# A change to a kernel

A Trainium2 kernel in Tile. Each change is traced through the code before it is run; then its result is given, and at the end why.

## The inputs

The reference program's inputs, by name, type and shape:

~~~text
L0_attn_hidden_states: float32 [16, 256, 128]
L0_attn_Wq: float32 [128, 128]
L0_attn_Wk: float32 [128, 128]
L0_attn_Wv: float32 [128, 128]
L0_attn_conv_q: float32 [128, 4]
L0_attn_conv_k: float32 [128, 4]
L0_attn_conv_v: float32 [128, 4]
L0_attn_Wb: float32 [4, 128]
L0_attn_Wmix: float32 [4, 128]
L0_attn_norm_w: float32 [32]
L0_attn_Wo: float32 [128, 128]
L0_ffn_Wq: float32 [128, 128]
L0_ffn_bq: float32 [128]
L0_ffn_Wk: float32 [128, 128]
L0_ffn_bk: float32 [128]
L0_ffn_Wv: float32 [128, 128]
L0_ffn_bv: float32 [128]
L0_ffn_Wo: float32 [128, 128]
L0_ffn_bo: float32 [128]
L0_ffn_gW: float32 [128, 8]
L0_ffn_gb: float32 [8]
L0_ffn_W1: float32 [8, 128, 256]
L0_ffn_b1: float32 [8, 256]
L0_ffn_W2: float32 [8, 256, 128]
L0_ffn_b2: float32 [8, 128]
L0_ffn_ln1_g: float32 [128]
L0_ffn_ln1_b: float32 [128]
L0_ffn_ln2_g: float32 [128]
L0_ffn_ln2_b: float32 [128]
L1_attn_w_in: float32 [128, 512]
L1_attn_conv_w: float32 [256, 1, 4]
L1_attn_conv_b: float32 [256]
L1_attn_w_B: float32 [256, 16]
L1_attn_w_C: float32 [16, 256]
L1_attn_w_out: float32 [256, 128]
L1_ffn_Wg: float32 [8, 128]
L1_ffn_W1: float32 [8, 256, 128]
L1_ffn_W2: float32 [8, 128, 256]
L1_ffn_W3: float32 [8, 256, 128]
L2_attn_w1: float32 [128, 128]
L2_attn_w2: float32 [128, 128]
L2_attn_v: float32 [128, 1]
L2_ffn_centroids: float32 [8, 128]
L2_ffn_ln_g: float32 [128]
L2_ffn_ln_b: float32 [128]
L2_ffn_w1: float32 [8, 128, 512]
L2_ffn_b1: float32 [8, 512]
L2_ffn_w2: float32 [8, 512, 128]
L2_ffn_b2: float32 [8, 128]
L3_attn_pos_embed: float32 [4, 256, 128]
L3_attn_W_Q: float32 [16, 128, 64]
L3_attn_b_Q: float32 [16, 64]
L3_attn_W_K: float32 [16, 128, 64]
L3_attn_b_K: float32 [16, 64]
L3_attn_W_V: float32 [16, 128, 64]
L3_attn_b_V: float32 [16, 64]
L3_attn_W_O: float32 [16, 64, 128]
L3_attn_b_O: float32 [128]
L3_ffn_gate_w: float32 [6, 128]
L3_ffn_gate_b: float32 [6]
L3_ffn_ew1: float32 [6, 128, 128]
L3_ffn_ew2: float32 [6, 128, 128]
L3_ffn_ew3: float32 [6, 128, 128]
L3_ffn_fc1: float32 [128, 128]
L3_ffn_fc2: float32 [128, 128]
L3_ffn_fc3: float32 [128, 128]
~~~

## The kernel

This version passes the check below. Parts that the changes do not touch are left out, as marked.

~~~python
from contextlib import ExitStack, contextmanager
import numpy as np
import concourse.bass as bass
import concourse.tile as tile
from concourse import mybir
from concourse.ap import dram_disjoint_views
FP = mybir.dt.float32
FR = mybir.dt.float32r
HP = mybir.dt.float16
I32 = mybir.dt.int32
AF = mybir.ActivationFunctionType
ALU = mybir.AluOpType
AX = mybir.AxisListType
PSUM = bass.MemoryType.PSUM
P = 128
# ... lines 16 to 124 left out
def rsqrt(K, pool, x, n, eps, scale=1.0, tag="rs"):
# ... lines 126 to 138 left out
def load(K, pool, name, shape=None, eng=None, tag=None):
# ... lines 140 to 147 left out
def load_split(K, pool, name, scale=WS, cols=None):
# ... lines 149 to 159 left out
def split(K, pool, t, name, scale=WS, out=None):
    nc = K.nc
    hi, lo = out or tuple(pool.tile(list(t.shape), HP, name=name + n) for n in ("_hi", "_lo"))
    nc.scalar.activation(hi, t, AF.Copy, scale=scale)
    nc.vector.scalar_tensor_tensor(lo, t, scale, hi, ALU.mult, ALU.subtract)
    return hi, lo
def cut(w, s):
    return w[0][:, s], w[1][:, s]
def mm3(K, out, l, r, start=True, stop=True, place=False):
# ... lines 169 to 174 left out
    for m in i if place else ():
        in_place(K, m)
def bank(K, lane=None):
    K.turn += 1
    if lane is None:
        lane = K.lane[K.turn % len(K.lane)]
    return K.ps.tile([P, 512], FP, name=f"ps{lane}", bufs=K.banks[lane])
@contextmanager
def lane(K, *lanes):
    old, K.lane = K.lane, lanes
    yield
    K.lane = old
def lanes(K, es, *n):
    K.ps = es.enter_context(K.tc.tile_pool(name=f"psum{K.turn}", bufs=1, space=PSUM))
    K.banks, K.lane = n, (0, 1)
# ... lines 190 to 194 left out
        st = pool.tile([P, 6], FP, name=tag + "st")
# ... lines 196 to 212 left out
def x_normal(K, out, x, ln, blk, n=0, eng=None):
# ... lines 214 to 220 left out
def ln_rows(K, wk, x, g, b, tag, eng=None):
# ... lines 222 to 227 left out
def transposed_parts(K, pool, x, tag, bufs=None, place=False):
# ... lines 229 to 231 left out
    for j in range(n):
        i = nc.tensor.transpose(ps[:, 128 * j : 128 * j + 128], x[:, j, :], K.ident)
        if place:
            in_place(K, i)
# ... lines 236 to 248 left out
class Dispatch:
    def __init__(self, K, es, E, name):
        nc = K.nc
        self.K, self.E = K, E
        p = es.enter_context(K.tc.tile_pool(name=name, bufs=1))
        self.wk = es.enter_context(K.tc.tile_pool(name=name + "w", bufs=2))
# ... lines 255 to 268 left out
    def scatter(self, rows, idx):
        self.K.nc.gpsimd.indirect_dma_start(
            out=self.views[self.nv], out_offset=bass.IndirectOffsetOnAxis(ap=idx, axis=0), in_=rows, in_offset=None
        )
        self.nv += 1
    def choose(self, L, sel):
        K, wk = self.K, self.wk
# ... lines 276 to 282 left out
        for s in range(2):
            nc.vector.tensor_tensor(eq, L, bc(m8[:, :, s : s + 1]), ALU.is_equal)
            if s:
                nc.vector.tensor_tensor(eq, eq, sel[:, 0], ALU.subtract)
            nc.vector.tensor_tensor(eq, eq, K.iota.unsqueeze(1).to_broadcast([P, 4, 8]), ALU.mult)
            nc.vector.tensor_reduce(ix.rearrange("p n a -> p (n a)"), eq, AX.X, ALU.max)
            nc.vector.tensor_tensor(sel[:, s], eq, bc(ix), ALU.is_equal)
        return m8
    def place(self, blk, sel, rows):
        K, wk, E = self.K, self.wk, self.E
        nc = K.nc
        both = wk.tile([P, 4, E], HP, name="both")
        nc.vector.tensor_tensor(both, sel[:, 0, :, 0:E], sel[:, 1, :, 0:E], ALU.add)
# ... lines 296 to 310 left out
        nc.vector.tensor_tensor(
            pf, sel[:, :, :, 0:E], self.eix.unsqueeze(1).unsqueeze(1).to_broadcast([P, 2, 4, E]), ALU.mult
        )
        nc.vector.tensor_reduce(self.ex[:, :, js], pf, AX.X, ALU.add)
        nc.vector.tensor_tensor(pf, sel[:, :, :, 0:E], base[:, 0:4].unsqueeze(1).to_broadcast([P, 2, 4, E]), ALU.mult)
# ... lines 316 to 322 left out
        K, E = self.K, self.E
# ... lines 324 to 373 left out
    def tile(self, wk, t):
        nc = self.K.nc
        r = nc.sync.value_load(self.tab[0:1, 0, t : t + 1], min_val=0, max_val=self.E * CAP)
        x = wk.tile([P, 2, D], FP, name="mt_x", bufs=3)
        nc.sync.dma_start(x, rows_of(self.XD[bass.ds(r, 256), :]))
        return x
# ... lines 380 to 385 left out
        K = self.K
# ... lines 387 to 401 left out
class Delta:
    CS = 4096.0
    def __init__(self, K, es):
        nc, tc = K.nc, K.tc
        self.K = K
# ... lines 407 to 409 left out
        with tc.tile_pool(name="l0tap", bufs=2) as tp:
            w = load(K, tp, "l0_wqkv")
            for k, (hi, lo) in enumerate(self.taps):
# ... lines 413 to 415 left out
                nc.scalar.activation(hi, c, AF.Copy)
                nc.vector.tensor_tensor(lo, c, hi, ALU.subtract)
        self.wk = es.enter_context(tc.tile_pool(name="l0wk", bufs=1))
# ... lines 419 to 439 left out
    def prepare(self, half, xn, G):
        K, wk = self.K, self.wk
# ... lines 442 to 448 left out
        for i in range(3):
# ... lines 450 to 460 left out
            yield
# ... lines 462 to 470 left out
        yield
# ... lines 472 to 481 left out
        yield
# ... lines 483 to 486 left out
        yield
        for b in range(2):
# ... lines 489 to 499 left out
            yield
# ... lines 501 to 506 left out
            yield
# ... lines 508 to 512 left out
            yield
    def solve(self, G):
        K, wk = self.K, self.wk
# ... lines 516 to 518 left out
        for j in range(1, 31):
# ... lines 520 to 525 left out
            if j % 2 == 0:
                yield
        nc.vector.transpose(G.AT, A)
    def product(self, blocks, eng, rhs):
        K = self.K
# ... lines 531 to 536 left out
    def finish1(self, G, F):
        K, wk = self.K, self.wk
# ... lines 539 to 548 left out
        yield
    def finish2(self, G, F):
        K, wk = self.K, self.wk
# ... lines 552 to 561 left out
        yield
    def finish3(self, G, F):
        K, wk = self.K, self.wk
# ... lines 565 to 574 left out
        yield
# ... lines 576 to 578 left out
        for n in range(1, 7):
# ... lines 580 to 582 left out
            yield
# ... lines 584 to 587 left out
        yield
    def finish5(self, G, F):
        K, wk = self.K, self.wk
# ... lines 591 to 596 left out
        yield
# ... lines 598 to 605 left out
        yield
    def finish6(self, G, F):
        K, wk = self.K, self.wk
# ... lines 609 to 616 left out
        yield
    def begin(self, G, XNT):
        K, wk = self.K, self.wk
# ... lines 620 to 622 left out
        for half in range(2):
# ... lines 624 to 626 left out
            in_place(K, i)
            yield from self.prepare(half, xn, G)
        yield from self.solve(G)
    def finish(self, G):
# ... lines 631 to 634 left out
        for t in range(4 + len(stages) - 1):
            for i in reversed(range(len(stages))):
                if 0 <= t - i < 4:
                    yield from stages[i](G, F[t - i])
    def run(self, XNT):
        G = [Ctx() for _ in range(4)]
        for g in range(4):
            G[g].g = g
            yield from self.begin(G[g], XNT)
            if g:
                yield from self.finish(G[g - 1])
        yield from self.finish(G[3])
def in_place(K, i):
    if K.mark:
        K.tc.add_manual_dep(i.ins, K.mark, K.after, reason="keeps its place beside other work")
class Beside:
    def __init__(self, K, pieces, lane):
        self.K, self.pieces, self.lane, self.n, self.done = K, pieces, lane, 0, False
    def until(self, n):
        while self.n < n and not self.done:
            with lane(self.K, self.lane):
                self.done = next(self.pieces, self) is self
            self.n += 1
class Attn0:
    def __init__(self, K, es, vec):
        nc = K.nc
        self.K = K
        self.vec = vec
        wp = es.enter_context(K.tc.tile_pool(name="l0fw", bufs=1))
        self.wk = es.enter_context(K.tc.tile_pool(name="l0f", bufs=2))
# ... lines 665 to 701 left out
        K, wk = self.K, self.wk
# ... lines 703 to 714 left out
        K = self.K
        C.q = self.wk.tile([P, 4, 512], HP, name="stk")
# ... lines 717 to 719 left out
        K = self.K
# ... lines 721 to 734 left out
        K, wk = self.K, self.wk
# ... lines 736 to 806 left out
    def out(self, b, z, xr):
        K, wk = self.K, self.wk
        nc = K.nc
        for qt in range(2):
            p2 = bank(K)
            nc.tensor.transpose(p2[:, 0:128], z[:, qt], K.ident)
            zT = wk.tile([P, 128], FP, name="zT")
            nc.scalar.activation(zT, p2[:, 0:128], AF.Copy)
            nc.tensor.matmul(p2[:, 128:256], zT, self.o, start=True, stop=True)
            nc.vector.tensor_tensor(xr[:, 2 * b + qt, :], xr[:, 2 * b + qt, :], p2[:, 128:256], ALU.add)
    def run(self, enter, first, done, beside):
        K, wk = self.K, self.wk
# ... lines 819 to 821 left out
        for blk in range(NB):
            C = Ctx()
# ... lines 824 to 841 left out
        for t, _, f, on in sorted(plan, key=lambda e: e[:2]):
            beside(t)
            with lane(K, on):
                f()
    def gates(self, blk, dsp, x1, keep):
        K, wk = self.K, self.wk
# ... lines 848 to 858 left out
        sel = wk.tile([P, 2, 4, 8], FP, name="sel")
        m8 = dsp.choose(L, sel)
# ... lines 861 to 868 left out
        nc.vector.tensor_tensor(ew, sel, E.unsqueeze(1).to_broadcast([P, 2, 4, 8]), ALU.mult)
# ... lines 870 to 873 left out
        dsp.place(blk, sel, x1)
# ... lines 875 to 885 left out
def l0_experts(K, es, dsp, dr):
    nc = K.nc
    wp = es.enter_context(K.tc.tile_pool(name="l0e", bufs=1))
    wk = es.enter_context(K.tc.tile_pool(name="l0ew", bufs=2))
# ... lines 890 to 895 left out
    def enter(t):
        dr.until(n + 4 * t)
# ... lines 898 to 926 left out
def layer0(K, stages):
    nc, tc = K.nc, K.tc
    xd = K.ap["x"]
    XNT = K.nc.dram_tensor("xnt0_d", [NB, P, 1024], HP, kind="Internal").ap()
# ... lines 931 to 933 left out
    with ExitStack() as es:
        lanes(K, es, 3, 2, 0, 1, 1, 1)
        st = es.enter_context(tc.tile_pool(name="l0st", bufs=1))
# ... lines 937 to 943 left out
        with lane(K, 0):
            with ExitStack() as ea:
# ... lines 946 to 967 left out
                at.run(enter, first, done, lambda t: dr.until((t - 10) * 0.9))
            with ExitStack() as ee, lane(K, 0, 1):
# ... lines 970 to 972 left out
        with lane(K, 0):
            for blk in range(NB):
                rows = K.X[:, 4 * blk : 4 * blk + 4, :]
                nc.sync.dma_start(rows, blk_rows(KD, blk))
                dr.until(dr.n + 12)
# ... lines 978 to 980 left out
        dr.until(10000)
# ... lines 982 to 1003 left out
def onehot_slots(K, wk, lo, hi, name="oh"):
# ... lines 1005 to 1007 left out
    nc.vector.tensor_scalar(a, K.slot16, lo, None, ALU.is_ge)
    nc.vector.tensor_scalar(b, K.slot16, hi, None, ALU.is_ge)
    nc.vector.tensor_tensor(a, a, b, ALU.subtract)
    return a
def l1_route(K, st, wk, XNT, mx):
# ... lines 1013 to 1035 left out
    vi = V.bitcast(I32)
    nc.vector.tensor_scalar(key, vi, 31, -(1 << 31), ALU.arith_shift_right, ALU.bitwise_or)
    nc.vector.tensor_tensor(key, key, vi, ALU.bitwise_xor)
    part = st.tile([P, 2, 256], I32, name="part1")
    nc.vector.tensor_scalar(part[:, 0], key, 14, None, ALU.logical_shift_right)
    nc.vector.tensor_scalar(part[:, 1], key, 0x3FFF, None, ALU.bitwise_and)
    kf = st.tile([P, 2, 256], FP, name="keyf")
    nc.vector.tensor_copy(kf[:, 0], part[:, 0])
    nc.vector.tensor_copy(kf[:, 1], part[:, 1])
    def search(v, first, rounds, tag):
        base = st.tile([P, 1], FP, name=tag)
        nc.vector.memset(base, first)
        for r in reversed(range(rounds)):
            d = dig[:, 7 * r : 7 * r + 7]
            ta = wk.tile([P, 3], FP, name="ta")
            nc.vector.scalar_tensor_tensor(ta, base.to_broadcast([P, 3]), -1.0, d[:, 4:7], ALU.mult, ALU.add)
            tv = wk.tile([P, 4], FP, name="tv")
            nc.vector.tensor_scalar(tv, d[:, 0:4], base, None, ALU.add)
            ca = wk.tile([P, 3], FP, name="ca")
            cv = wk.tile([P, 4], FP, name="cv")
            for i in range(3):
                nc.scalar.activation(junk[:, 0], v, AF.Sign, bias=ta[:, i : i + 1], accum_out=ca[:, i : i + 1])
            for i in range(4):
                nc.vector.tensor_scalar(junk[:, 1], v, tv[:, i : i + 1], None, ALU.is_ge, ALU.add, accum_out=cv[:, i : i + 1])
            ps = bank(K)
            nc.tensor.matmul(ps[:, 4:7], K.ones32, c16, start=True, stop=False)
            nc.tensor.matmul(ps[:, 4:7], half, ca, start=False, stop=True)
            K.mark = nc.tensor.matmul(ps[:, 0:4], same, cv, start=True, stop=True).ins.name
            mx.until(mx.n + 1)
            c7 = wk.tile([P, 7], FP, name="c7")
            dg = wk.tile([P, 1], FP, name="dg")
            nc.vector.tensor_scalar(c7, ps[:, 0:7], 511.5, None, ALU.is_ge, ALU.add, accum_out=dg)
            nc.vector.scalar_tensor_tensor(base, dg, 8.0**r, base, ALU.mult, ALU.add)
        return base
    hi = search(kf[:, 0], 0.0, 6, "kh")
    v = st.tile([P, 256], FP, name="keyv")
    nc.vector.tensor_scalar(v, kf[:, 0], hi, None, ALU.is_equal)
    nc.vector.scalar_tensor_tensor(v, kf[:, 1], 1.0, v, ALU.add, ALU.mult)
    nc.vector.tensor_scalar(kf[:, 0], kf[:, 0], hi, 70000.0, ALU.is_gt, ALU.mult)
    nc.vector.tensor_tensor(v, v, kf[:, 0], ALU.add)
    lo = search(v, 1.0, 5, "kl")
    both = st.tile([P, 2], I32, name="khl")
    nc.vector.tensor_copy(both[:, 0:1], hi)
    nc.vector.tensor_scalar(lo, lo, -1.0, None, ALU.add)
    nc.vector.tensor_copy(both[:, 1:2], lo)
    nc.vector.scalar_tensor_tensor(both[:, 0:1], both[:, 0:1], 14, both[:, 1:2], ALU.logical_shift_left, ALU.bitwise_or)
    thr = to_threshold(K, wk, both[:, 0:1], 1)
    c1 = wk.tile([P, 1], FP, name="cnt")
    nc.vector.tensor_scalar(junk[:, 1], V, thr, None, ALU.is_gt, ALU.add, accum_out=c1)
    ps = bank(K)
    nc.tensor.matmul(ps[:, 0:1], same, c1, start=True, stop=True)
    above = ps[:, 0:1]
    tn = st.tile([P, 3], FP, name="tn")
    nc.vector.tensor_copy(tn[:, 0:1], thr)
    nc.vector.tensor_scalar(tn[:, 1:2], above, -1.0, 512.0, ALU.mult, ALU.add)
    nc.vector.tensor_reduce(tn[:, 2:3], V, AX.X, ALU.max)
    ps = bank(K)
    for i in range(3):
        nc.tensor.transpose(ps[:, 128 * i : 128 * i + 128], tn[:, i : i + 1].to_broadcast([P, P]), K.ident)
    R = st.tile([P, 2, E], FP, name="thrp")
    nc.vector.tensor_copy(R, ps[:, 0:256].rearrange("p (i q) -> p i q", q=128)[:, :, 0:E])
    M = st.tile([P, E], FP, name="maxp")
    nc.vector.tensor_reduce(M, ps[:, 256:384].rearrange("p (w e) -> p e w", e=E), AX.X, ALU.max)
    bc = lambda t: t.unsqueeze(2).to_broadcast([P, E, 32])
    eq = st.tile([P, E, 32], FP, name="eq")
    nc.vector.tensor_tensor(eq, S, bc(R[:, 0]), ALU.is_equal)
    sel = st.tile([P, E, 32], FP, name="sel1")
    nc.vector.tensor_tensor(sel, S, bc(R[:, 0]), ALU.is_gt)
    C, _, _ = prefix(K, st, wk, eq, E, "pe")
    nc.vector.tensor_tensor(C, C, bc(R[:, 1]), ALU.is_le)
    nc.vector.tensor_tensor(C, C, eq, ALU.mult)
    nc.vector.tensor_tensor(sel, sel, C, ALU.add)
    C, lo, hi = prefix(K, st, wk, sel, E, "ps")
    idx = st.tile([P, E, 4], I32, name="idx1")
    slots(K, st, wk, C, lo, hi, E, idx, "s1")
    return idx, M
# ... lines 1112 to 1120 stand in the diff
    nc.tensor.matmul(ps[:, 0:E], K.utri, t16, start=True, stop=True)
    lo = st.tile([P, E], FP, name=tag + "lo")
    nc.vector.tensor_copy(lo, ps[:, 0:E])
    nc.vector.tensor_tensor(C, C, lo.unsqueeze(2).to_broadcast([P, E, 32]), ALU.add)
    hi = st.tile([P, E], FP, name=tag + "hi")
    nc.vector.tensor_copy(hi, C[:, :, 31])
    return C, lo, hi
def slots(K, st, wk, C, lo, hi, E, idx, tag):
    nc = K.nc
    R = st.tile([P, E, 33], HP, name=tag + "R")
    nc.vector.tensor_copy(R[:, :, 0:32], C)
    nc.vector.tensor_copy(R[:, :, 32:33], K.pix.unsqueeze(1).to_broadcast([P, E, 1]))
    for e0 in range(0, E, 2):
        ps = bank(K)
        ne = min(2, E - e0)
        es = slice(e0, e0 + ne)
        for e in range(e0, e0 + ne):
            oh = onehot_slots(K, wk, lo[:, e : e + 1], hi[:, e : e + 1])
            for t in range(4):
                c = ((e - e0) * 4 + t) * 33
                nc.tensor.matmul(ps[:, c : c + 33], oh[:, 128 * t : 128 * t + 128], R[:, e], start=True, stop=True)
        cw = ps[:, 0 : 132 * ne].rearrange("p (e t w) -> p e t w", e=ne, t=4)
        le = st.tile([P, ne, 4, 32], FP, name=tag + "le")
        nc.vector.tensor_tensor(le, cw[:, :, :, 0:32], K.slotp.unsqueeze(1).unsqueeze(3).to_broadcast([P, ne, 4, 32]), ALU.is_le)
        n = st.tile([P, ne, 4], FP, name=tag + "n")
        nc.vector.tensor_reduce(n, le, AX.X, ALU.add)
        nc.vector.scalar_tensor_tensor(idx[:, es], cw[:, :, :, 32], 32.0, n, ALU.mult, ALU.add)
def l1_mixer(K, wp, wk, XNT, S):
    nc = K.nc
    wz = load_split(K, wp, "l1_win", cols=slice(256, 512))
    cw = load_row(K, wp, "l1_conv", 1280).rearrange("p (k c) -> p k c", k=5)
    w = wk.tile([P, 256], FP, name="winx", bufs=1)
    nc.sync.dma_start(w, K.ap["l1_win"][:, 0:256])
    tap = []
    for k in range(4):
        t = wk.tile([P, 256], FP, name="wtap")
        nc.gpsimd.tensor_tensor(t, w, cw[:, k], ALU.mult)
        tap.append(split(K, wp, t, f"tap{k}"))
    cb = wp.tile([P, 256], HP, name="cb")
    nc.gpsimd.memset(cb, 0.0)
    nc.gpsimd.tensor_scalar(cb[0:1], cw[0:1, 4], WS, None, ALU.mult)
    nc.gpsimd.tensor_scalar(cb[32:33], cw[32:33, 4], WS, None, ALU.mult)
    t = wk.tile([P, 256], FP, name="wtap")
    nc.gpsimd.tensor_scalar(t[32:33], cw[32:33, 4], WS, None, ALU.mult)
    nc.gpsimd.tensor_tensor(cb[32:33], t[32:33], cb[32:33], ALU.subtract)
    one = wp.tile([P, 512], HP, name="one1")
    nc.gpsimd.memset(one, 1.0)
    wb = load(K, wp, "l1_wb")
    nc.gpsimd.tensor_scalar(wb, wb, 0.05 / WS, None, ALU.mult)
    wc = load(K, wp, "l1_wc")
    wout = load(K, wp, "l1_wout")
    nc.gpsimd.tensor_scalar(wout, wout, 0.5 / WS, None, ALU.mult)
    decay = wp.tile([P, 512], FP, name="decay")
    nc.gpsimd.memset(decay, 0.9)
    for b in range(2):
        nc.gpsimd.memset(decay[:, 256 * b : 256 * b + 1], 0.0)
    yield
    H = []
    for half in range(2):
        xcs = []
        for c in range(4):
            blk = 2 * c + half
            xc = wk.tile([P, 2, 512], FP, name="xc", bufs=4)
            for ch in range(2):
                ps = bank(K)
                cs = slice(128 * ch, 128 * ch + 128)
                in_place(K, nc.tensor.matmul(ps, cb[:, cs], one, start=True, stop=False))
                pv = ps.rearrange("p (b t) -> p b t", b=2)
                for k in (3, 2, 1, 0):
                    xv = XNT[:, :, 512 * blk : 512 * blk + 512].rearrange("p a (b t) -> p a b t", b=2)[:, :, :, : 253 + k]
                    mm3(K, pv[:, :, 3 - k :], cut(tap[k], cs), (xv[:, 0], xv[:, 1]), start=False, stop=(k == 0))
                th = wk.tile([P, 512], FP, name="thm")
                nc.scalar.activation(th, ps, AF.Tanh, scale=0.5 / WS)
                yield
                in_place(K, nc.vector.scalar_tensor_tensor(xc[:, ch], th, 1.0, ps, ALU.add, ALU.mult))
# ... lines 1196 to 1205 left out
    for blk in range(NB):
        c, half = blk // 2, blk % 2
        yz = wk.tile([P, 2, 512], FP, name="yz")
        for ch in range(2):
            zp, yp = bank(K), bank(K)
            in_place(K, nc.tensor.matmul(yp, wc[:, 256 * c + 128 * ch : 256 * c + 128 * ch + 128], H[half], start=True, stop=True))
# ... lines 1212 to 1214 left out
            yield
            in_place(K, nc.vector.scalar_tensor_tensor(th, th, 1.0, zp, ALU.add, ALU.mult))
# ... lines 1217 to 1225 left out
    yield
def l1_experts(K, wp, wk, idx, M, XND, YD, mx):
# ... lines 1228 to 1234 left out
    for e in range(8):
        G = wk.tile([P, 4, D], FP, name="G", bufs=3)
        for t in range(4):
            nc.gpsimd.indirect_dma_start(out=G[:, t, :], out_offset=None, in_=XND, in_offset=bass.IndirectOffsetOnAxis(ap=idx[:, e, t : t + 1], axis=0))
# ... lines 1239 to 1251 left out
        for f in range(2):
            h1, h3 = bank(K), bank(K)
            c = 512 * e + 128 * f
            mm3(K, h1, cut(w13, slice(c, c + 128)), parts(xt))
            mm3(K, h3, cut(w13, slice(c + 256, c + 384)), parts(xt))
            th = wk.tile([P, 512], FP, name="th1")
            K.mark = nc.scalar.activation(th, h1, AF.Tanh, scale=0.5 / WS).ins.name
            nc.vector.scalar_tensor_tensor(th, th, 1.0, h1, ALU.add, ALU.mult)
            nc.vector.tensor_tensor(hT[:, f], th, h3, ALU.mult)
            mx.until(mx.n + 1)
        yp = bank(K)
        y = wk.tile([P, 4, D], FP, name="y1")
        new = []
        for t in range(4):
            s = slice(128 * t, 128 * t + 128)
            for f in range(2):
                nc.tensor.matmul(yp[:, s], hT[:, f, s], w2[:, (2 * e + f) * D : (2 * e + f + 1) * D], start=(f == 0), stop=(f == 1))
            nc.vector.tensor_scalar(y[:, t], yp[:, s], ex[:, t : t + 1], None, ALU.mult)
            i = nc.gpsimd.indirect_dma_start(
                out=YD[t], out_offset=bass.IndirectOffsetOnAxis(ap=idx[:, e, t : t + 1], axis=0), in_=y[:, t, :], in_offset=None, compute_op=ALU.add
            )
            for o in last:
                K.tc.add_manual_dep(i.ins, o, K.after, reason="adds to the same rows in turn")
            new.append(i.ins.name)
        last = new
def layer1(K, stages):
    nc, tc = K.nc, K.tc
    XND = nc.dram_tensor("xn1_d", [NT, D], FP, kind="Internal").ap()
    YB = nc.dram_tensor("y1_d", [NT, D], FP, kind="Internal").ap()
    with ExitStack() as es:
        lanes(K, es, 2, 3, 3)
        st = es.enter_context(tc.tile_pool(name="l1st", bufs=1))
        wk = es.enter_context(tc.tile_pool(name="l1wk", bufs=2))
        z = st.tile([P, 512], FP, name="zero1")
        nc.gpsimd.memset(z, 0.0)
        for b in range(NB):
            nc.sync.dma_start(rows_of(YB[512 * b : 512 * b + 512, :]), z.rearrange("p (j d) -> p j d", d=D))
        YD = dram_disjoint_views(YB, 4)
        XNT = st.tile([P, 2, NT], HP, name="XNT1")
        S = nc.dram_tensor("s1_d", [NT, D], FP, kind="Internal").ap()
        for blk in range(NB):
            xb = K.X[:, 4 * blk : 4 * blk + 4, :]
            if blk % 4 == 0:
                ln = x_stats(K, wk, blk)
            xn = wk.tile([P, 4, D], FP, name="xn1")
            x_normal(K, xn, xb, ln, blk, 1)
            nc.sync.dma_start(rows_of(XND[512 * blk : 512 * blk + 512, :]), xn)
            ps = bank(K)
            for j in range(4):
                nc.tensor.transpose(ps[:, 128 * j : 128 * j + 128], xn[:, j, :], K.ident)
            s = slice(512 * blk, 512 * blk + 512)
            nc.scalar.activation(XNT[:, 0, s], ps, AF.Copy)
            nc.vector.tensor_tensor(XNT[:, 1, s], ps, XNT[:, 0, s], ALU.subtract)
        mx = Beside(K, l1_mixer(K, st, wk, XNT, S), 1)
        mx.done = "g1" in stages
        mx.until(6)
        if "s1" not in stages:
            with lane(K, 0):
                idx, M = l1_route(K, st, wk, XNT, mx)
            with lane(K, 0, 2):
                l1_experts(K, st, wk, idx, M, XND, YD, mx)
        mx.until(1000)
        K.mark = None
        for blk in range(NB):
            rows = K.X[:, 4 * blk : 4 * blk + 4, :]
            sb = wk.tile([P, 4, D], FP, name="sb1")
            if "g1" not in stages:
                nc.sync.dma_start(sb, rows_of(S[512 * blk : 512 * blk + 512, :]))
            if "s1" in stages:
                nc.vector.tensor_copy(rows, sb)
                continue
            g = wk.tile([P, 4, D], FP, name="g1", bufs=3)
            nc.sync.dma_start(g, rows_of(YB[512 * blk : 512 * blk + 512, :]))
            silu_half(K, wk, g, g)
            if "g1" in stages:
                nc.vector.tensor_copy(rows, g)
                continue
            nc.vector.tensor_tensor(g, g, sb, ALU.mult)
            nc.gpsimd.tensor_tensor(rows, rows, g, ALU.add)
# ... lines 1331 to 1337 stand in the diff
        si = S.bitcast(I32)
        key = st.tile([P, 8, 32], I32, name="key2")
        nc.vector.tensor_scalar(key, si, 31, -(1 << 31), ALU.arith_shift_right, ALU.bitwise_or)
        nc.vector.tensor_tensor(key, key, si, ALU.bitwise_xor)
        h = st.tile([P, 8, 32], I32, name="half2")
        self.hi = st.tile([P, 8, 32], FP, name="hi2")
        self.lo = st.tile([P, 8, 32], FP, name="lo2")
        nc.vector.tensor_scalar(h, key, 16, None, ALU.logical_shift_right)
        nc.vector.tensor_copy(self.hi, h)
        nc.vector.tensor_scalar(key, key, 0xFFFF, None, ALU.bitwise_and)
        nc.vector.tensor_copy(self.lo, key)
    def search(self, v, first, tag, beside):
        K, wk = self.K, self.wk
        nc = K.nc
        base = wk.tile([P, 1], FP, name=tag)
        nc.vector.memset(base, first)
        for r in range(4):
            ge = wk.tile([P, 15, 32], HP, name="ge")
            nc.vector.scalar_tensor_tensor(
                ge,
                v.unsqueeze(1).to_broadcast([P, 15, 32]),
                base,
                self.dig[:, 15 * r : 15 * r + 15].unsqueeze(2).to_broadcast([P, 15, 32]),
                ALU.subtract,
                ALU.is_ge,
            )
            ps = bank(K)[:, 0:120]
            gv = ge.rearrange("p n (a b) -> p a n b", a=4)
            for a in range(4):
                i = nc.tensor.matmul(ps, K.ones16, gv[:, a], start=(a == 0), stop=(a == 3))
            K.mark = i.ins.name
            if r or tag == "bh":
                beside()
            cnt = wk.tile([P, 15], FP, name="cnt2")
            nc.vector.tensor_reduce(cnt, ps.rearrange("p (n b) -> p n b", b=8), AX.X, ALU.add)
            dg = wk.tile([P, 1], FP, name="dg2")
# ... lines 1374 to 1384 stand in the diff
        else:
            H = self.search(hi, 0.0, "bh", beside)
            v = wk.tile([P, 32], FP, name="v2")
            t = wk.tile([P, 32], FP, name="t2")
            nc.vector.tensor_scalar(t, hi, H, None, ALU.is_equal)
            nc.vector.scalar_tensor_tensor(v, lo, 1.0, t, ALU.add, ALU.mult)
            nc.vector.tensor_scalar(t, hi, H, 70000.0, ALU.is_gt, ALU.mult)
            nc.vector.tensor_tensor(v, v, t, ALU.add)
            L = self.search(v, 1.0, "bl", beside)
            eq = wk.tile([P, 32], FP, name="eq2")
            n = wk.tile([P, 2], HP, name="n2")
            C = wk.tile([P, 32], FP, name="C2")
            nf = wk.tile([P, 1], FP, name="nf2")
            nc.vector.tensor_scalar(eq, v, L, None, ALU.is_equal)
            nc.vector.tensor_scalar(s, v, L, None, ALU.is_gt, ALU.add, accum_out=nf)
            nc.vector.tensor_copy(n[:, 0:1], nf)
            nc.vector.tensor_tensor_scan(C, K.carry[:, 0:32], eq, 0.0, ALU.mult, ALU.add)
            nc.vector.tensor_copy(n[:, 1:2], C[:, 31:32])
            ps = bank(K)
            nc.tensor.matmul(ps[:, 0:1], K.ones16, n[:, 0:1], start=True, stop=False)
            K.mark = nc.tensor.matmul(ps[:, 0:1], K.utri, n[:, 1:2], start=False, stop=True).ins.name
            beside()
            q = wk.tile([P, 1], FP, name="q2")
            nc.vector.tensor_copy(q, ps[:, 0:1])
            nc.vector.scalar_tensor_tensor(C, C, q, self.full, ALU.add, ALU.is_le)
            nc.vector.tensor_tensor(C, C, eq, ALU.mult)
# ... lines 1411 to 1418 stand in the diff
        self.K, self.XN, self.XNT, self.S = K, XN, XNT, S
        wp = es.enter_context(K.tc.tile_pool(name="l2a", bufs=1))
        self.wk = es.enter_context(K.tc.tile_pool(name="l2aw", bufs=2))
        self.w = load_split(K, wp, "l2_w12")
        self.v = load(K, wp, "l2_v")
        self.band = load(K, wp, "band")
        self.sel = load(K, wp, "sel16")
        self.pq = []
        for i in range(2):
            p = wp.tile([P, 2, 272], FP, name=f"PT{i}")
            q = wp.tile([P, 2, 288], FP, name=f"QT{i}")
            nc.gpsimd.memset(p[:, :, 0:7], 0.0)
            nc.gpsimd.memset(p[:, :, 263:], 0.0)
            nc.gpsimd.memset(q[:, :, 0:15], 0.0)
            nc.gpsimd.memset(q[:, :, 271:], 0.0)
            self.pq.append((p, q))
    def project(self, blk, B):
        K = self.K
        B.pq = p, q = self.pq[blk % 2]
        xt = parts(self.XNT, slice(512 * blk, 512 * blk + 512))
        for i, dst in enumerate((q[:, :, 15:271], p[:, :, 7:263])):
            ps = bank(K)
            mm3(K, ps, cut(self.w, slice(128 * i, 128 * i + 128)), xt, place=True)
            K.nc.scalar.activation(dst, ps.rearrange("p (b t) -> p b t", b=2), AF.Copy, scale=1.0 / WS)
        yield
    def run(self):
        B = [Ctx() for _ in range(NB)]
        for t in range(NB + 2):
            todo = [f(t - i, B[t - i]) for i, f in ((2, self.mix), (1, self.scores), (0, self.project)) if 0 <= t - i < NB]
            while todo:
                for g in list(todo):
                    if next(g, self) is self:
                        todo.remove(g)
                    else:
                        yield
    def scores(self, blk, B):
        K, wk = self.K, self.wk
        nc = K.nc
        PT, QT = B.pq
        ss = bank(K)
        for b in range(2):
            p = PT[:, b].rearrange("p (k m) -> p m k", m=16).unsqueeze(3).to_broadcast([P, 16, 17, 16])
            q = QT[:, b]
            win = bass.AP(tensor=q.tensor, offset=q.offset, ap=[q.ap[0], [1, 16], [16, 17], [1, 16]])
            for h in range(2):
                A = wk.tile([P, 8, 17, 16], FP, name="A2", bufs=3)
                ms = slice(8 * h, 8 * h + 8)
                nc.gpsimd.tensor_tensor(A, p[:, ms], win[:, ms], ALU.add)
                nc.scalar.activation(A, A, AF.Tanh)
                Af = A.rearrange("p m k i -> p m (k i)")
                for i in range(2):
                    for c in range(4):
                        m = 8 * h + 2 * c + i
                        o = nc.tensor.matmul(
                            ss[32 * c : 32 * c + 32, 256 * b : 256 * b + 256],
                            self.v[:, 2 * h + i],
                            Af[:, m - 8 * h, 15 - m : 271 - m],
                            start=(h == 0 and i == 0),
                            stop=(h == 1 and i == 1),
                            tile_position=(0, 32 * c),
                        )
                        in_place(K, o)
                yield
        B.sc = wk.tile([P, 512], FP, name="sc2")
        nc.scalar.activation(B.sc, ss, AF.Copy)
    def mix(self, blk, B):
        K, wk = self.K, self.wk
        nc = K.nc
        sc = B.sc
        ps = bank(K)
        for j in range(4):
            in_place(K, nc.tensor.transpose(ps[:, 128 * j : 128 * j + 128], sc[:, 128 * j : 128 * j + 128], K.ident))
        sv = ps.rearrange("p (j c r) -> p j c r", j=4, c=4)[:, :, :, 0:4]
        mx = wk.tile([P, 4], FP, name="mx2")
        nc.vector.tensor_reduce(mx, sv, AX.XY, ALU.max)
        E = wk.tile([P, 4, 4, 4], FP, name="E2")
# ... lines 1495 to 1499 left out
        yield
        ps = bank(K)
        for j in range(4):
            in_place(K, nc.tensor.transpose(ps[0:16, 128 * j : 128 * j + 128], E[:, j].rearrange("p c r -> p (c r)"), K.ident))
        wT = wk.tile([16, 512], FP, name="wT2")
        nc.scalar.activation(wT, ps[0:16, :], AF.Copy)
        yield
        ws = bank(K)
        in_place(K, nc.tensor.matmul(ws, self.sel, wT, start=True, stop=True))
        op = bank(K)
        for b in range(2):
# ... lines 1511 to 1514 left out
            for t in range(2):
                j = 2 * b + t
                for i in range(2):
# ... lines 1518 to 1520 left out
                    in_place(K, o)
            yield
# ... lines 1523 to 1525 left out
class Experts2:
    def __init__(self, K, es, ND, gb, gW):
        nc = K.nc
        self.K, self.ND = K, ND
        wp = es.enter_context(K.tc.tile_pool(name="l2e", bufs=1))
        self.wk = es.enter_context(K.tc.tile_pool(name="l2ew", bufs=2))
# ... lines 1532 to 1537 left out
        self.YD = nc.dram_tensor("y2_d", [NT, D], FP, kind="Internal").ap()
        self.views = dram_disjoint_views(self.YD, 32)
    def weights(self):
        K = self.K
        for c in range(8):
            s = slice(512 * c, 512 * c + 512)
            t = K.wtmp.tile([P, 512], FP, name="wtmp")
            in_place(K, K.nc.sync.dma_start(t, K.ap["l2_w1"][:, s]))
# ... lines 1546 to 1551 left out
            yield
    def run(self, e, idx):
        K, wk = self.K, self.wk
        nc = K.nc
        G = wk.tile([P, 4, D], FP, name="G2")
        for t in range(4):
            nc.gpsimd.indirect_dma_start(out=G[:, t, :], out_offset=None, in_=self.ND, in_offset=bass.IndirectOffsetOnAxis(ap=idx[:, 0, t : t + 1], axis=0))
        xt = transposed_parts(K, wk, G, "xgt2", place=True)
        yield
        hT = [wk.tile([P, 512], FP, name="hT2", bufs=5) for _ in range(4)]
        for f in range(4):
# ... lines 1563 to 1567 left out
            yield
        yp = bank(K)
        y = wk.tile([P, 4, D], FP, name="y2")
        for t in range(4):
            s = slice(128 * t, 128 * t + 128)
            for f in range(4):
                in_place(K, nc.tensor.matmul(yp[:, s], hT[f][:, s], self.w2[:, (4 * e + f) * D : (4 * e + f + 1) * D], start=(f == 0), stop=(f == 3)))
            yield
        nc.vector.scalar_tensor_tensor(
            y, yp.rearrange("p (t d) -> p t d", t=4), 0.5, self.b2[:, e * D : (e + 1) * D].unsqueeze(1).to_broadcast([P, 4, D]), ALU.mult, ALU.add
        )
        for t in range(4):
            nc.gpsimd.indirect_dma_start(
                out=self.views[4 * e + t], out_offset=bass.IndirectOffsetOnAxis(ap=idx[:, 0, t : t + 1], axis=0), in_=y[:, t, :], in_offset=None
            )
        yield
def layer2(K, stages):
    nc, tc = K.nc, K.tc
    ND = nc.dram_tensor("nrm2_d", [NT, D], FP, kind="Internal").ap()
    RD = nc.dram_tensor("r2_d", [NTL, P], FP, kind="Internal").ap()
    with ExitStack() as es:
        lanes(K, es, 2, 3, 3)
        st = es.enter_context(tc.tile_pool(name="l2st", bufs=1))
        wk = es.enter_context(tc.tile_pool(name="l2wk", bufs=2))
        XN = st.tile([P, NTL, D], FP, name="XN2")
        XNT = st.tile([P, 2, NT], HP, name="XNT2")
        S = nc.dram_tensor("s2_d", [NT, D], FP, kind="Internal").ap()
        gb = load(K, st, "l2_gb")
        gW = st.tile([P, 1], FP, name="gW2")
        nc.gpsimd.tensor_scalar(gW, gb[:, 0:1], WS, None, ALU.mult)
        K.lane = 0, 2
        R2 = st.tile([P, NTL], FP, name="R2")
        for blk in range(NB):
            js = slice(4 * blk, 4 * blk + 4)
            xb = K.X[:, js, :]
            if blk % 4 == 0:
                r, m, mv = x_stats(K, wk, blk)
                v = wk.tile([P, 16], FP, name="lxw")
                nc.vector.tensor_tensor(v, mv[:, :, 1], r, ALU.mult)
                nc.vector.tensor_tensor(v, v, r, ALU.mult)
                r2 = rsqrt(K, wk, v, 16, 1e-5, tag="ly")
                nc.vector.tensor_copy(R2[:, 4 * blk : 4 * blk + 16], r2)
                rr, mm = (wk.tile([P, 16], FP, name="lx" + n) for n in "ab")
                nc.vector.tensor_tensor(rr, r, r2, ALU.mult)
                nc.vector.tensor_tensor(mm, m, r2, ALU.mult)
            xn = XN[:, js, :]
            x_normal(K, xn, xb, (r, m), blk, 1)
            nm = wk.tile([P, 4, D], FP, name="nm2")
            x_normal(K, nm, xb, (rr, mm), blk, 4, nc.gpsimd)
            nc.sync.dma_start(rows_of(ND[512 * blk : 512 * blk + 512, :]), nm)
            ps = bank(K)
            for j in range(4):
                nc.tensor.transpose(ps[:, 128 * j : 128 * j + 128], xn[:, j, :], K.ident)
            s = slice(512 * blk, 512 * blk + 512)
            nc.scalar.activation(XNT[:, 0, s], ps, AF.Copy)
            nc.vector.tensor_tensor(XNT[:, 1, s], ps, XNT[:, 0, s], ALU.subtract)
        ps = bank(K)[0:NTL, 0:P]
        nc.tensor.transpose(ps, R2, K.ident)
        rT = st.tile([NTL, P], FP, name="R2T")
        nc.scalar.activation(rT, ps, AF.Copy)
        nc.sync.dma_start(RD, rT)
        rw = st.tile([P, 32], FP, name="R2W")
        nc.sync.dma_start(rw, RD.rearrange("j (a w) -> (j a) w", w=32))
        cf = load(K, st, "l2_cen")
        cen = split(K, st, cf, "cen2", gW)
        ps = bank(K)
        nc.tensor.matmul(ps[:, 256:264], gb[:, 1:2].to_broadcast([P, P]), cf, start=True, stop=True)
        cb = st.tile([P, 8], FP, name="cenb")
        nc.scalar.activation(cb, ps[:, 256:264], AF.Copy, scale=WS)
        for w in range(32):
            mm3(K, ps[:, 8 * w : 8 * w + 8], (XNT[:, 0, w::32], XNT[:, 1, w::32]), cen)
        S8 = st.tile([P, 8, 32], FP, name="s82")
        nc.vector.tensor_tensor(S8, ps[:, 0:256].rearrange("p (w e) -> p e w", e=8), rw.unsqueeze(1).to_broadcast([P, 8, 32]), ALU.mult)
        nc.vector.tensor_tensor(S8, S8, cb.unsqueeze(2).to_broadcast([P, 8, 32]), ALU.add)
        at = Local(K, es, XN, XNT, S)
        ex = Experts2(K, es, ND, gb, gW)
        da = Beside(K, at.run(), 1)
        da.done = "g2" in stages
        PRE, RA, RX = 4, 1.1, 1.2
        da.until(PRE)
        if "s2" not in stages:
            with lane(K, 0):
                bal = Balanced(K, st, wk, S8)
                idx = [st.tile([P, 1, 4], I32, name=f"idx2_{e}") for e in range(8)]
# ... lines 1652 to 1657 stand in the diff
                C.n, C.e = 0, 0
# ... lines 1659 to 1667 stand in the diff
        K.mark = None
        for blk in range(NB):
            js = slice(4 * blk, 4 * blk + 4)
            rows = K.X[:, js, :]
            sb = wk.tile([P, 4, D], FP, name="sb2")
            if "g2" not in stages:
                nc.sync.dma_start(sb, rows_of(S[512 * blk : 512 * blk + 512, :]))
            if "s2" in stages:
                nc.vector.tensor_copy(rows, sb)
                continue
            g = wk.tile([P, 4, D], FP, name="g2")
            nc.sync.dma_start(g, rows_of(ex.YD[512 * blk : 512 * blk + 512, :]))
            nc.vector.scalar_tensor_tensor(g, XN[:, js], 0.5, g, ALU.mult, ALU.add)
            silu_half(K, wk, g, g)
            if "g2" in stages:
                nc.vector.tensor_copy(rows, g)
                continue
            nc.vector.tensor_tensor(g, g, sb, ALU.mult)
            nc.gpsimd.tensor_tensor(rows, rows, g, ALU.add)
class Heads:
    def __init__(self, K, es, SD):
        nc = K.nc
        self.K, self.SD = K, SD
        wp = es.enter_context(K.tc.tile_pool(name="l3a", bufs=1))
        self.wk = es.enter_context(K.tc.tile_pool(name="l3aw", bufs=2))
        self.wq, self.wk_, self.wv = (load_split(K, wp, "l3_w" + n) for n in "qkv")
        self.b = load(K, wp, "l3_bqk")
        nc.gpsimd.tensor_scalar(self.b, self.b, WS, None, ALU.mult)
        bv = load(K, wp, "l3_bv")
        self.wo = load(K, wp, "l3_wo")
        bo = load_row(K, wp, "l3_bo", D)
        ps = bank(K)
        for c in range(8):
            nc.tensor.matmul(ps[:, 0:D], bv[:, c : c + 1].to_broadcast([P, P]), self.wo[:, c * D : (c + 1) * D], start=(c == 0), stop=(c == 7))
        self.bo = wp.tile([P, D], FP, name="l3_bo_t")
        nc.vector.tensor_tensor(self.bo, ps[:, 0:D], bo, ALU.add)
        up = load(K, wp, "up")
        self.up = wp.tile([P, P], HP, name="up16")
        nc.gpsimd.tensor_copy(self.up, up)
        self.big = wp.tile([P, P], HP, name="big16")
        nc.gpsimd.tensor_scalar(self.big, K.ident, 60000.0, None, ALU.mult)
        sp = load(K, wp, "spread")
        self.spread = wp.tile([P, 2, P], HP, name="spread16")
        nc.gpsimd.tensor_copy(self.spread.rearrange("p i q -> p (i q)"), sp)
        self.kpad = []
        for i in range(4):
            t = wp.tile([P, 2, 2, 2, 256], HP, name=f"kp{i}")
            nc.gpsimd.memset(t, 0.0)
            self.kpad.append(t)
        self.rz = []
        for i in range(3):
            t = wp.tile([P, 2, P], FP, name=f"rz3_{i}")
            nc.gpsimd.memset(t, 0.0)
            self.rz.append(t)
        self.n = 0
    def keys(self, c, xn):
        K, wk = self.K, self.wk
        nc = K.nc
        s = slice(128 * c, 128 * c + 128)
        q, k = (wk.tile([P, 2, 512], HP, name=n + "3", bufs=4 if n == "q" else 2) for n in "qk")
        for t, w, b in ((q, self.wq, self.b[:, c : c + 1]), (k, self.wk_, self.b[:, 8 + c : 9 + c])):
            ps = bank(K)
            mm3(K, ps, cut(w, s), parts(xn))
            nc.scalar.activation(t[:, 0], ps, AF.Identity, bias=b)
            nc.vector.scalar_tensor_tensor(t[:, 1], ps, b, t[:, 0], ALU.add, ALU.subtract)
        kp = self.kpad[self.n % 4]
        self.n += 1
        for h in range(2):
            r = slice(64 * h, 64 * h + 64)
            nc.sync.dma_start(kp[r, :, h].rearrange("p a b t -> p a (b t)"), k[r])
        return q, kp
    def values(self, xn, b):
        K, wk = self.K, self.wk
        V = wk.tile([P, 2, 1024], FP, name="V3")
        for kt in range(2):
            s = slice(256 * b + 128 * kt, 256 * b + 128 * kt + 128)
            for i in range(2):
                ps = bank(K)
# ... lines 1746 to 1749 left out
        K, wk = self.K, self.wk
# ... lines 1751 to 1772 left out
        K, wk = self.K, self.wk
# ... lines 1774 to 1787 left out
        K, wk = self.K, self.wk
# ... lines 1789 to 1819 left out
        K, wk = self.K, self.wk
# ... lines 1821 to 1829 left out
        K = self.K
# ... lines 1831 to 1861 left out
class Experts3:
    def __init__(self, K, es, dsp, ZD):
        nc = K.nc
        self.K, self.dsp, self.ZD = K, dsp, ZD
        wp = es.enter_context(K.tc.tile_pool(name="l3e", bufs=1))
        self.wk = es.enter_context(K.tc.tile_pool(name="l3ew", bufs=2))
# ... lines 1868 to 1875 left out
    def gates(self, blk, rows, xn):
        K, wk, dsp = self.K, self.wk, self.dsp
# ... lines 1878 to 1891 left out
        sel = wk.tile([P, 2, 4, 8], FP, name="sel3")
        m8 = dsp.choose(L, sel)
# ... lines 1894 to 1898 left out
        dsp.place(blk, sel, rows)
    def shared(self, blk, xn):
        K, wk = self.K, self.wk
# ... lines 1902 to 1914 left out
        K, wk, dsp = self.K, self.wk, self.dsp
# ... lines 1916 to 1933 left out
def layer3(K, stages):
    nc, tc = K.nc, K.tc
    SD = nc.dram_tensor("s3_d", [NT, D], FP, kind="Internal").ap()
    with ExitStack() as es:
        lanes(K, es, 2, 6)
        st = es.enter_context(tc.tile_pool(name="l3st", bufs=1))
        wk = es.enter_context(tc.tile_pool(name="l3wk", bufs=2))
        XNT = st.tile([P, NB, 2, 512], HP, name="XNT3")
# ... lines 1942 to 1945 left out
        with lane(K, 0):
# ... lines 1947 to 1961 left out
        if "g3" not in stages:
            with lane(K, 1):
# ... lines 1964 to 1983 left out
    K = Ctx()
    K.tc, K.nc, K.ap = tc, nc, ap
    with ExitStack() as es:
        cst = es.enter_context(tc.tile_pool(name="cst", bufs=1))
        K.turn = 0
        K.mark = None
        K.after = mybir.DependencyInfo(mybir.DependencyClass.Sync, mybir.DependencyReason.DATA)
        K.wtmp = es.enter_context(tc.tile_pool(name="wtmp", bufs=2))
        def open_x():
            K.X = es.enter_context(tc.tile_pool(name="xp", bufs=1, side="right")).tile([P, NTL, D], FP, name="X")
        K.open_x = open_x
        K.ident = load(K, cst, "ident")
        K.iota = load(K, cst, "iota")
        K.mtix = load(K, cst, "mtix")
        u = load(K, cst, "utri")
        K.utri = cst.tile([P, P], HP, name="utri16")
        nc.gpsimd.tensor_copy(K.utri, u)
        K.ones16 = cst.tile([P, P], HP, name="ones16")
        nc.gpsimd.memset(K.ones16, 1.0)
        K.ones32 = cst.tile([P, P], FP, name="ones32")
        nc.gpsimd.memset(K.ones32, 1.0)
        K.slot16 = cst.tile([P, 512], HP, name="slot16")
# ... lines 2006 to 2008 left out
        K.slotp = load(K, cst, "slotp")
        K.pix = load(K, cst, "pix")
        K.carry = cst.tile([P, 256], FP, name="carry")
# ... lines 2012 to 2026 left out
def kernel(**inputs):
    import concourse.bacc as bacc
    from concourse.bass_utils import run_bass_kernel_spmd
# ... lines 2030 to 2037 left out
~~~

## The check

Each version is built for the chip and then run in the instruction-level simulator with its race detector on. The run must end, and the outputs must be finite and agree with the reference within bounds. A version can fail by a data race, a semaphore race, a deadlock, NaN or inf, wrong values, a read of memory that it has not written, or a refusal by the build. The simulator fills memory that was never written with NaN and refuses most reads of bytes that still belong to an earlier tile. Tile gives a tile its slot at its first write; tiles of one tag take their slots in the order in which the code first writes them, while other ready work may be reordered; a deadlock over slots is found when the kernel is built.

## Change 1, to the kernel above

~~~diff
--- before.py
+++ after.py
@@ -1112,9 +1112,10 @@
 def prefix(K, st, wk, x, E, tag):
     nc = K.nc
     C = st.tile([P, E, 32], FP, name=tag + "C")
-    nc.vector.tensor_tensor_scan(
+    i = nc.vector.tensor_tensor_scan(
         C.rearrange("p e w -> p (e w)"), K.carry[:, 0 : 32 * E], x.rearrange("p e w -> p (e w)"), 0.0, ALU.mult, ALU.add
     )
+    in_place(K, i)
     t16 = wk.tile([P, E], HP, name=tag + "t")
     nc.vector.tensor_copy(t16, C[:, :, 31])
     ps = bank(K)
@@ -1331,7 +1332,7 @@
 class Balanced:
     def __init__(self, K, st, wk, S):
         nc = K.nc
-        self.K, self.st, self.wk = K, st, wk
+        self.K, self.st, self.wk, self.sel = K, st, wk, {}
         self.dig = load_row(K, st, "dig4", 60)
         self.full = st.tile([P, 32], FP, name="c512")
         nc.gpsimd.memset(self.full, 512.0)
@@ -1374,11 +1375,11 @@
             nc.vector.tensor_scalar(cnt, cnt, 511.5, None, ALU.is_ge, ALU.add, accum_out=dg)
             nc.vector.scalar_tensor_tensor(base, dg, 16.0 ** (3 - r), base, ALU.mult, ALU.add)
         return base
-    def take(self, e, idx, beside):
+    def take(self, e, beside):
         K, wk = self.K, self.wk
         nc = K.nc
         hi, lo = self.hi[:, e], self.lo[:, e]
-        sel = wk.tile([P, 1, 32], FP, name="sel2")
+        self.sel[e] = sel = wk.tile([P, 1, 32], FP, name="sel2")
         s = sel[:, 0]
         if e == 7:
             nc.vector.tensor_scalar(s, hi, 0.0, None, ALU.is_ge)
@@ -1411,8 +1412,14 @@
             nc.vector.tensor_tensor(s, s, C, ALU.add)
             rest = self.hi[:, e + 1 :]
             nc.vector.scalar_tensor_tensor(rest, sel.to_broadcast([P, 7 - e, 32]), -1e6, rest, ALU.mult, ALU.add)
-        C, lo, hi = prefix(K, wk, wk, sel, 1, "p2")
-        slots(K, wk, wk, C, lo, hi, 1, idx, "s2")
+    def index(self, e, idx):
+        K, wk = self.K, self.wk
+        with lane(K, 0):
+            C, lo, hi = prefix(K, wk, wk, self.sel[e], 1, "p2")
+        yield
+        with lane(K, 0):
+            slots(K, wk, wk, C, lo, hi, 1, idx, "s2")
+        yield
 class Local:
     def __init__(self, K, es, XN, XNT, S):
         nc = K.nc
@@ -1652,6 +1659,7 @@
                 def run():
                     yield from ex.weights()
                     for e in range(8):
+                        yield from bal.index(e, idx[e])
                         yield from ex.run(e, idx[e])
                 dx = Beside(K, run(), 2)
                 C = Ctx()
@@ -1659,9 +1667,9 @@
                 def beside():
                     C.n += 1
                     da.until(PRE + RA * C.n)
-                    dx.until(min(8 + 10 * C.e, RX * C.n))
+                    dx.until(min(8 + 12 * C.e, RX * C.n))
                 for e in range(8):
-                    bal.take(e, idx[e], beside)
+                    bal.take(e, beside)
                     C.e = e + 1
                 dx.until(100)
         da.until(1000)
~~~

### Trace

1. The diff, in order.
   - `prefix`: the `tensor_tensor_scan` writing `C` (tag `p2C`, or `peC`/`psC` in layer 1) gets `in_place`, a Sync edge on `K.mark`.
   - `Balanced.__init__`: a Python dict `self.sel`.
   - `take`: loses `idx`, and stores its `sel2` tile (pool `l2wk`, 2 slots, [P,1,32] FP) in `self.sel[e]`.
   - End of `take`: `prefix` and `slots` leave it. A new generator `index` runs them in lane 0 (`ps0`, 2 banks) with two yields.
   - `run()` in layer 2: `yield from bal.index(e, idx[e])` before each `ex.run`.
   - `beside`: the cap changes from `8 + 10 * C.e` to `8 + 12 * C.e`. The closing `dx.until(100)` is unchanged context.

2. The scan's new edge. `tensor_tensor_scan` returns an instruction whose `.ins` is used, as other results are. In layer 1, `K.mark` at `prefix(..., "pe")` names the last search's `same` matmul, which is earlier in code. Nothing in that matmul reads `C`, so the edge points backwards. In layer 2 the mark is a matmul issued before the current `beside()`, also backwards. No cycle comes from the edge itself.

3. Pieces per generator. `weights`: 8 trips, one printed yield each, so 8. `index`: 2. `ex.run`: one after `transposed_parts`, 4 in the `f` loop, 4 in the `t` loop, one after the scatter, so 10. The old cap `8 + 10*C.e` agrees with 8 and 10, and the new one with 12. Piece numbers: `prefix` of expert e is piece 9+12e, its `slots` 10+12e, its scatter 20+12e.

4. `beside` calls. For e<7, search `bh` calls it in r=0..3 (4), `bl` in r=1..3 (3), and one call follows the `utri` matmul: 8 per take, 56 in all. The e=7 branch has none printed. `until(x)` runs pieces while `self.n < x`.
   - take 0: n=7 gives min(8, 8.4)=8; n=8 gives 8. Index 0 does not start, so `self.sel[0]` is not read early.
   - take 1, n=9: min(20, 10.8) runs pieces 9, 10, 11. `self.sel[0]` was written at the end of take 0.
   - take 2, n=17: 20.4 runs piece 21, prefix 1.
   - Prefix 2 at n=27 (take 3), prefix 3 at n=37 (take 4), prefix 4 at n=47 (take 5).
   - Prefix 5 needs piece 69; n=56 gives 67.2, so 68 pieces. It starts only after all takes.
   The cap keeps index e behind take e everywhere, so no `KeyError` arises.

5. Do two `sel2` slots suffice? `sel2` of take e+2 needs the scan of index e finished. For e=0..4 that scan is traced before the write. For e=5, `sel(7)` is written in take 7 while scan 5 is traced later, in `dx.until(100)`. Scan 5 needs `sel(5)`, the mark (take 6's `utri` matmul) and a `p2C` slot, whose earlier holders are finished by index 3 and 4. None of these needs `sel(7)`. Other ready work may be placed ahead of the blocked write, so the dependencies contain no cycle. `sel(6)` stays in the other slot until scan 6; `sel(7)` uses the slot of `sel(5)`.

6. PSUM lane 0 inside a search: `ps` (A) is written by the `ones16` matmuls, then `beside()` may open `prefix`'s bank (B) and `slots`'s bank (C). C may take A's slot, and then waits for A's `tensor_reduce` into `cnt`. That reduce reads only A, so it can go first. Where C took A's slot, the search's next bank waits for B's copy to `lo`, which reads only what the `utri` matmul wrote; it also follows C's first write, which needs nothing later of the search. This closes. The inner `with lane(K, 0)` exits before each yield, so lane 2 is restored for `ex.run`.

7. Data of `index`: `slots` writes `idx[e]` through `idx[:, es]` with es = 0:1, in the piece before the gather reads `idx[:, 0, t]`. The `rest` update still reads `sel` inside take. The operands and dtypes are those of the moved calls, and the pools do not grow.

8. The end of the run. After take 7, `dx.until(100)` continues from 68. Before the change the total was 8 + 8*10 = 88 pieces, under 100. Now it is 8 + 8*12 = 104. Does the loop stop short? `while self.n < n and not self.done` ends at `self.n == 100`. Expert 7: prefix is 93, slots 94, gather and transposes 95, the `f` loop 96 to 99, `t`=0 is piece 100. Pieces 101 to 103 (matmuls of t=1..3) and 104 are never traced. Piece 104 holds the `scalar_tensor_tensor` into `y` and the scatters to `self.views[28..31]`.

9. Does anything else drain `dx`? After the `with`, the printed code has `da.until(1000)`, which is `at.run()`, then `K.mark = None` and the output loop. Lines 1659 to 1667 are covered by the diff and contain no other drain. The unused `y` is never written, so it never takes a slot; the part-written `yp` has no reader.

10. Consequence in DRAM. `YD` (`y2_d`) is written only by the scatters visible here; lines 1532 to 1537 precede its creation. The threshold constant is 512, each index tile holds 128*4 = 512 tokens, and a [P,32] score plane covers 4096. Expert 7 takes whatever remains, 512 rows, which no other expert's scatter covers. The output loop then loads all of `ex.YD[512*blk : ...]` into `g`. Those 512 rows still hold the simulator's NaN fill. Unless a check stops the run first, `scalar_tensor_tensor(g, XN*0.5 + g)`, `silu_half` and the product with `sb` carry it into `K.X`, hence layer 3 and the output.

11. Weighing. The slot pressure on `sel2` and `ps0` closes by dependencies. The truncated generator is certain on every schedule, because piece counts are fixed in Python. It reads unwritten DRAM rows, and since such memory is filled with NaN, the visible sign should be NaN on the way to the output; naming it an unwritten read is the near alternative. A build-time deadlock over `sel(7)` is a lesser possibility. The forecast is a failure by NaN.

Verdict before the run: it produces NaN or inf (chance of passing: 3 in 100).

### Result

The version produced NaN or inf.

~~~text
NonfiniteError: y2_d has 8832 nan elements, 13.4765625%
~~~

## Trying a fix

Step 8 found it, with steps 9 and 10. In `y2_d`, 8832 elements at 13.4765625% make a read of 65536, one block of 512 rows by 128; 8832/128 is 69 unwritten rows, expert 7's share there. The drain must reach piece 104; the other printed closing drains have slack.

~~~diff
--- before.py
+++ after.py
@@ -1672,5 +1672,5 @@
                     bal.take(e, beside)
                     C.e = e + 1
-                dx.until(100)
+                dx.until(1000)
         da.until(1000)
         K.mark = None
~~~

With 1000 as bound, `self.done` ends the drain, so expert 7's remaining matmuls, `y` and the scatters to `self.views[28..31]` are traced as for the other experts. The `sel2` and `ps0` waits were already built up to piece 100; the four new pieces add one `y2` write after slots that earlier scatters free. Some risk remains that wrong values or a race stood behind the NaN stop, since the outputs were never compared. Chance of passing: 93 in 100.

The patched version passed the check.

The run confirms that the full drain clears the NaN and that the outputs agree with the reference, with the race detector quiet; the patched version was not run on a chip. The patch cures the fault, adds no ordering and gives up nothing of the change. That "the other printed closing drains have slack" rests in part on left-out lines for `mx` and `dr`, so it is a guess; no other printed drain calls for mending.

## Why change 1 failed

The deciding rule comes from the code: `while self.n < n and not self.done` stops a `Beside` at a piece count, finished or not, and the pieces past the count of its last `until` call never enter the built program. The slack between 88 pieces and the 100 of `dx.until(100)` protected the passing kernel.

A chip would be harmed too (not run): the built program lacks those scatters, so layer 2 would gate with whatever those DRAM rows held.

The trace in hindsight. The forecast was right. Step 8 decided it, with steps 9 and 10, and all three hold up to the load of `y2_d`, where the run stopped. Recounted: prefixes 2, 3 and 4 at n=27, 37 and 47, and 68 pieces after 56 calls, all hold. The failing run already settled step 11's doubt over `sel(7)`: the build found no deadlock. The patched version's pass bears out that the waits of steps 5 and 6 close with all the pieces traced. The piece count rests partly on left-out lines of `weights` and the `f` loop, taken to hold no further yield; the passing 88 and both results agree with that.

To carry over. When a change adds yields to a generator that is drained to a fixed count, recount all its pieces against the last drain call as well as against the pacing caps.
